# A change to a kernel

A Trainium2 kernel in Tile for eight cores. Each change is traced through the code before it is run; then its result is given, and at the end why.

## The inputs

From the reference program:

~~~python
kernel_name = 'mk_seq_postln_d2_jaxref_r8_84590e'
~~~

The reference program's inputs, by name, type and shape, before any split over the cores:

~~~text
L0_attn_x: bfloat16 [4, 1024, 128]
L0_attn_wq: bfloat16 [128, 1024]
L0_attn_wk_down: bfloat16 [128, 64]
L0_attn_wv_down: bfloat16 [128, 64]
L0_attn_wk_up: bfloat16 [32, 128]
L0_attn_wv_up: bfloat16 [32, 128]
L0_attn_wo: bfloat16 [1024, 128]
L0_ffn_rhs: bfloat16 [128, 128]
L1_attn_W_KQV: bfloat16 [384, 128]
L1_attn_W_O: bfloat16 [128, 128]
L1_ffn_W1: bfloat16 [512, 128]
L1_ffn_b1: bfloat16 [512]
L1_ffn_W2: bfloat16 [128, 512]
L1_ffn_b2: bfloat16 [128]
~~~

## The kernel

This version passes the check below. Parts that the changes do not touch are left out, as marked.

~~~python
import numpy as np
import concourse.bass as bass
import concourse.tile as tile
from concourse import mybir
from concourse.libnrt import (
    TRN2_NUM_CORES_PER_NODE,
    PhysicalAddress,
    get_dma_mask_from_physical,
    logical_to_physical_core_id,
)
BF = mybir.dt.bfloat16
F32 = mybir.dt.float32
ACTF = mybir.ActivationFunctionType
ALU = mybir.AluOpType
AX = mybir.AxisListType
ENG = mybir.EngineType
NODE = TRN2_NUM_CORES_PER_NODE
EPS = 1e-5
MAGIC = 12582912.0
GROUPS = [list(range(8))]
def input_shard_spec():
    return {}
def _phys_of(node_parity):
    return [logical_to_physical_core_id(lg, node_parity, trn_type="TRN2") for lg in range(NODE)]
def _bits(mask):
    return [e for e in range(16) if mask >> e & 1]
def _tables():
# ... lines 28 to 33 left out
    mask[0] = np.concatenate([np.tile(own, (1, 2)), np.tile(strict, (1, 2))], axis=0)
    mask[1] = np.concatenate([np.tile(own, (1, 2)), np.tile(own, (1, 2))], axis=0)
# ... lines 36 to 39 left out
    fr = np.tile(fr, (16, 1))
# ... lines 41 to 43 left out
    for p in range(128):
        qsel[p, (p // 8) % 4] = 1.0
    bsel = np.repeat(np.eye(4, dtype=np.float32)[:, :, None], 128, axis=2).astype(bf)
    return bsel, mask.astype(bf), cs.astype(bf), qsel.astype(bf)
LAT = {
    ("PE", "DVE"): 200, ("PE", "ACT"): 200, ("PE", "POOL"): 200, ("DVE", "PE"): 178, ("ACT", "PE"): 176, ("POOL", "PE"): 170,
    ("ACT", "DVE"): 155, ("DVE", "ACT"): 170, ("DVE", "DVE"): 127, ("POOL", "DVE"): 75, ("DVE", "POOL"): 155,
    ("POOL", "POOL"): 100, ("PE", "PE"): 0, ("ACT", "ACT"): 0, ("POOL", "ACT"): 100, ("ACT", "POOL"): 155,
}
class Op:
    def __init__(self, eng, dur, fn, deps, acq, rel, ready, bias):
        self.eng, self.dur, self.fn, self.acq, self.rel, self.ready, self.bias = eng, dur, fn, acq, rel, ready, bias
        self.deps = [d if isinstance(d, tuple) else (d, None) for d in deps if d is not None]
        self.users = []
        self.rank = None
class Hold:
    def __init__(self, kind):
        self.kind, self.slot, self.left = kind, None, 0
class Planner:
    def __init__(self, slots):
        self.ops = []
        self.slots = {k: list(range(n)) for k, n in slots.items()}
    def op(self, eng, dur, fn, *deps, acq=None, rel=None, ready=0, bias=0):
        o = Op(eng, dur, fn, deps, acq, rel, ready, bias)
        if rel is not None:
            rel.left += 1
        for d, _ in o.deps:
            d.users.append(o)
        self.ops.append(o)
        return o
    def lat(self, d, o, extra):
        return LAT[(d.eng, o.eng)] if extra is None else extra
    def run(self):
        for o in reversed(self.ops):
            best = 0
            for u in o.users:
                for d, e in u.deps:
                    if d is o:
                        best = max(best, u.rank + self.lat(o, u, e))
            o.rank = best + o.dur + o.bias
        free = {}
        waiting = {}
        for o in self.ops:
            waiting.setdefault(o.eng, []).append(o)
            free[o.eng] = 0
        for o in self.ops:
            o.end = None
        t, left = 0, len(self.ops)
        releases = []
        while left:
            progressed = False
            nxt = []
            for r in list(releases):
                if r[0] <= t:
                    r[1].left -= 1
                    if r[1].left == 0:
                        self.slots[r[1].kind].append(r[1].slot)
                        self.slots[r[1].kind].sort()
                    releases.remove(r)
                else:
                    nxt.append(r[0])
            for eng, lst in waiting.items():
                if free[eng] > t:
                    nxt.append(free[eng])
                    continue
                cand = []
                for o in lst:
                    if any(d.end is None for d, _ in o.deps):
                        continue
                    rt = max([o.ready] + [d.end + self.lat(d, o, e) for d, e in o.deps])
                    if rt > t:
                        nxt.append(rt)
                        continue
                    if o.acq is not None and not self.slots[o.acq.kind]:
                        continue
                    cand.append(o)
                if cand:
                    o = max(cand, key=lambda c: c.rank)
                    lst.remove(o)
                    if o.acq is not None:
                        o.acq.slot = self.slots[o.acq.kind].pop(0)
                    o.fn()
                    o.start, o.end = t, t + o.dur
                    free[eng] = o.end
                    if o.rel is not None:
                        releases.append((o.end + 180, o.rel))
                        nxt.append(o.end + 180)
                    nxt.append(o.end)
                    left -= 1
                    progressed = True
            if not progressed:
                t = min(n for n in nxt if n > t)
def kernel(tc: tile.TileContext, ins: dict, outs: list) -> None:
# ... lines 137 to 143 left out
    ins = {k: v[tuple(slice(None) for _ in v.shape)] for k, v in ins.items()}
    pools = []
    def pool(**kw):
        g = tc.tile_pool(**kw)
        pools.append(g)
        return g.__enter__()
    K = pool(name="konst", bufs=1)
    W = pool(name="work", bufs=4)
    PP = pool(name="probs", bufs=6)
    PS = pool(name="psum", bufs=1, space=bass.MemoryType.PSUM)
    s_tiles = [PS.tile([128, 2, 512], F32, tag=f"S{i}", name=f"S{i}") for i in range(3)]
    acc_t = PS.tile([128, 512], F32, tag="acc", name="acc")
    mt_t = PS.tile([128, 512], F32, tag="mt", name="mt")
    V, A, G, T = nc.vector, nc.scalar, nc.gpsimd, nc.tensor
    def as_bf(ap):
        return ap.bitcast(BF)
    def acopy(dst, src):
        A.activation(dst, src, ACTF.Copy)
    def mm(o, l, r, start=True, stop=True, skip=False):
        T.matmul(o, lhsT=l, rhs=r, start=start, stop=stop, skip_group_check=skip)
    pid_s = nc.sync.partition_id()
    par_s, bat_s = pid_s % 2, pid_s // 2
    pid_a = nc.scalar.partition_id()
    par_a, bat_a = pid_a % 2, pid_a // 2
    x = ins["L0_attn_x"]
    xk = K.tile([128, 8, 128], BF, name="xk")
    xv = x.rearrange("b (kb r two) d -> b two r kb d", two=2, r=64)
    ident = K.tile([128, 128], BF, name="ident")
    wq = K.tile([128, 1024], BF, name="wq")
    wku = K.tile([32, 128], BF, name="wku")
    wvu = K.tile([32, 128], BF, name="wvu")
    wkd = K.tile([128, 64], BF, name="wkd")
    wvd = K.tile([128, 64], BF, name="wvd")
    xres = K.tile([128, 4, 128], BF, name="xres")
    wo = K.tile([128, 8, 128], BF, name="wo")
    rhs = K.tile([128, 128], BF, name="rhs")
    wkqv = K.tile([128, 3, 128], BF, name="wkqv")
    wo1 = K.tile([128, 128], BF, name="wo1")
    w1 = K.tile([128, 4, 128], BF, name="w1")
    w2 = K.tile([128, 512], BF, name="w2")
    b1r = K.tile([4, 128], BF, name="b1r")
    bsel = K.tile([4, 4, 128], BF, name="bsel")
    b2 = K.tile([1, 128], BF, name="b2")
    maskt = K.tile([128, 128], BF, name="maskt")
    csT = K.tile([128, 2, 2, 4, 128], BF, name="csT")
    qself = K.tile([128, 4], BF, name="qself")
    A.dma_start(out=wq[:], in_=ins["L0_attn_wq"][:, :])
    nc.sync.dma_start(out=xk[0:64, 0:2], in_=xv[bass.ds(bat_s, 1), bass.ds(par_s, 1), :, 0:2, :])
    A.dma_start(out=xk[64:128, 0:2], in_=xv[bass.ds(bat_a, 1), bass.ds(1 - par_a, 1), :, 0:2, :])
    nc.sync.dma_start(out=xk[0:64, 2:8], in_=xv[bass.ds(bat_s, 1), bass.ds(par_s, 1), :, 2:8, :])
    A.dma_start(out=xk[64:128, 2:8], in_=xv[bass.ds(bat_a, 1), bass.ds(1 - par_a, 1), :, 2:8, :])
    G.memset(ident[:], 1.0)
    G.affine_select(
        out=ident[:], in_=ident[:], pattern=[[1, 128]], compare_op=ALU.is_equal, fill=0.0, base=0, channel_multiplier=-1
    )
    G.dma_start(out=wku[:], in_=ins["L0_attn_wk_up"][:, :])
    G.dma_start(out=wkd[:], in_=ins["L0_attn_wk_down"][:, :])
    G.dma_start(out=wvd[:], in_=ins["L0_attn_wv_down"][:, :])
    nc.sync.dma_start(out=maskt[:], in_=t_mask[bass.ds(par_s, 1), :, :])
    nc.sync.dma_start(out=wvu[:], in_=ins["L0_attn_wv_up"][:, :])
    nc.sync.dma_start(out=rhs[:], in_=ins["L0_ffn_rhs"][:, :])
    nc.sync.dma_start(out=wo[:], in_=ins["L0_attn_wo"].rearrange("(h k) d -> k h d", h=8))
    xrv = x.rearrange("b (c r two) d -> b two r c d", two=2, r=128)
    nc.sync.dma_start(out=xres[:], in_=xrv[bass.ds(bat_s, 1), bass.ds(par_s, 1), :, :, :])
    nc.sync.dma_start(out=wkqv[:], in_=ins["L1_attn_W_KQV"].rearrange("(k e) d -> e k d", k=3))
    nc.sync.dma_start(out=wo1[:], in_=ins["L1_attn_W_O"][:, :])
    nc.sync.dma_start(out=qself[:], in_=t_qsel[:, :])
    for half, dyn in ((0, par_s), (1, 1 - par_s)):
        nc.sync.dma_start(out=csT[:, half], in_=t_cs[bass.ds(dyn, 1), :, :, :, :])
    nc.sync.dma_start(out=w1[:], in_=ins["L1_ffn_W1"].rearrange("(b f) e -> f b e", b=4))
    nc.sync.dma_start(out=w2[:], in_=ins["L1_ffn_W2"][:, :])
    nc.sync.dma_start(out=b1r[:], in_=ins["L1_ffn_b1"].rearrange("(b f) -> b f", b=4))
    nc.sync.dma_start(out=b2[:], in_=ins["L1_ffn_b2"].unsqueeze(0))
    nc.sync.dma_start(out=bsel[:], in_=t_bsel[:, :, :])
    pd = [K.tile([128, 2, 2, 256], BF, name=f"pd{i}") for i in range(4)]
    v0 = K.tile([128, 8, 2, 33], BF, name="v0")
    v1 = K.tile([128, 8, 16, 9], BF, name="v1")
    neghalf = K.tile([128, 1], F32, name="neghalf")
    ones_f = K.tile([128, 128], F32, name="ones_f")
    ones_b = K.tile([1, 128], BF, name="ones_b")
    x2T = K.tile([128, 4, 2, 128], BF, name="x2T")
    every = K.tile([128, 4, 8, 128], BF, name="every")
    for t in pd:
        G.memset(t[:, :, :, 0:64], 0.0)
    G.memset(v0[:, :, :, 32:33], 1.0)
    G.memset(neghalf[:], -0.5)
    G.memset(ones_f[:], 1.0)
    G.memset(ones_b[:], 1.0)
    G.memset(v1[:, :, :, 8:9], 1.0)
    G.memset(every[:], 0.0)
    P = Planner({"S": 3, "mt": 1})
    op = P.op
    def S(h):
        return s_tiles[h.slot]
    xT = K.tile([128, 8, 2, 64], BF, name="xT")
    wkuT = K.tile([128, 32], BF, name="wkuT")
    wqT = K.tile([128, 8, 128], BF, name="wqT")
    wqk = K.tile([128, 4, 2, 2, 32], BF, name="wqk")
    wkd4 = K.tile([128, 2, 2, 32], BF, name="wkd4")
    for dup in range(2):
        op("POOL", 150, lambda dup=dup: G.tensor_copy(wkd4[:, :, dup, :], wkd[:].rearrange("p (g l) -> p g l", g=2)), ready=4300)
    wkd_op = P.ops[-1]
    hq = Hold("S")
    def f():
        for h in range(8):
            T.transpose(as_bf(S(hq)[:, h // 4, 128 * (h % 4) // 2 : 128 * (h % 4) // 2 + 64]), wq[:, h * 128 : (h + 1) * 128], ident[:])
    o_wqT = op("PE", 856, f, acq=hq, ready=3200)
    hk = Hold("mt")
    o_kuT = op("PE", 107, lambda: T.transpose(as_bf(mt_t[:, 0:16]), wku[:], ident[0:32, 0:32]), acq=hk, ready=3300)
    c_kuT = op("DVE", 85, lambda: V.tensor_copy(wkuT[:], as_bf(mt_t[:, 0:16])), o_kuT, rel=hk)
    c_wq0 = op("DVE", 331, lambda: V.tensor_copy(wqT[:, 0:4].rearrange("p a b -> p (a b)"), as_bf(S(hq)[:, 0, 0:256])), o_wqT, rel=hq)
    c_wq1 = op("ACT", 478, lambda: acopy(wqT[:, 4:8].rearrange("p a b -> p (a b)"), as_bf(S(hq)[:, 1, 0:256])), o_wqT, rel=hq)
    hx0 = Hold("S")
    def f():
        for i in range(2):
            T.transpose(as_bf(S(hx0)[:, 0, 64 * i : 64 * i + 64]), xk[:, i, :], ident[:])
    o_x0 = op("PE", 214, f, acq=hx0, ready=3800)
    c_x0 = op("DVE", 198, lambda: V.tensor_copy(xT[:, 0:2].rearrange("p a h r -> p (a h r)"), as_bf(S(hx0)[:, 0, 0:128])), o_x0, rel=hx0)
    hqk = Hold("S")
    def f():
        for h in range(8):
            mm(S(hqk)[:, 0, 32 * h : 32 * h + 32], wqT[:, h, :], wkuT[:])
    o_qk = op("PE", 216, f, c_wq0, c_wq1, c_kuT, acq=hqk)
    def qk_src():
        return S(hqk)[:, 0, 0:256].rearrange("p (g j l) -> p j g l", g=2, l=32)
    c_qk0 = op("DVE", 331, lambda: V.tensor_copy(wqk[:, :, :, 0, :], qk_src()), o_qk, rel=hqk)
    c_qk1 = op("ACT", 264, lambda: acopy(wqk[:, :, :, 1, :], qk_src()), o_qk, rel=hqk)
    hx1 = Hold("S")
    def f():
        for i in range(6):
            T.transpose(as_bf(S(hx1)[:, 0, 64 * i : 64 * i + 64]), xk[:, 2 + i, :], ident[:])
    o_x1 = op("PE", 642, f, acq=hx1, ready=4700)
    c_x1 = [
        op("ACT", 372, lambda: acopy(xT[:, 2:5].rearrange("p a h r -> p (a h r)"), as_bf(S(hx1)[:, 0, 0:192])), o_x1, rel=hx1),
        op("DVE", 460, lambda: V.tensor_copy(xT[:, 5:8].rearrange("p a h r -> p (a h r)"), as_bf(S(hx1)[:, 0, 192:384])), o_x1, rel=hx1),
    ]
    k0 = K.tile([128, 1024], BF, name="k0")
    q0 = K.tile([128, 4, 4, 128], BF, name="q0")
    K0, Q0, V0 = [None] * 4, [None] * 4, [None] * 4
    def proj0(c):
        xdep = [c_x0] if c == 0 else ([c_x1[0]] if c == 1 else c_x1)
        h1, h2 = Hold("mt" if c == 0 else "S"), Hold("S")
        on_act = c <= 1
        def b1_():
            return mt_t if c == 0 else S(h1)[:, 0, :]
        def f():
            t = b1_()
            mm(t[:, 0:256], wkd4[:].rearrange("p g u l -> p (g u l)"), xT[:, 2 * c : 2 * c + 2].rearrange("p a h r -> p (a h r)"))
            for i in range(2):
                mm(t[:, 256 + 64 * i : 320 + 64 * i], xT[:, 2 * c + i].rearrange("p h r -> p (h r)"), wvd[:])
        o = op("PE", 320, f, *xdep, wkd_op, acq=h1, ready=5100)
        e = "ACT" if on_act else "DVE"
        cp = acopy if on_act else V.tensor_copy
        K0[c] = op(e, 264 if on_act else 331, lambda: cp(k0[:, c * 256 : (c + 1) * 256], b1_()[:, 0:256]), o, rel=h1)
        V0[c] = op(
            e, 158 if on_act else 198,
            lambda: cp(v0[:, 2 * c : 2 * c + 2, :, 0:32], b1_()[:, 256:384].rearrange("p (a g l) -> p a g l", a=2, g=2)),
            o, rel=h1,
        )
        def f():
            for j in range(4):
                mm(
                    S(h2)[:, j // 2, 128 * (j % 2) : 128 * (j % 2) + 128],
                    wqk[:, j].rearrange("p g u l -> p (g u l)"),
                    xT[:, 2 * c : 2 * c + 2, 0, :],
                )
        o = op("PE", 428, f, *xdep, c_qk0, c_qk1, acq=h2)
        def qcp(cp, j2):
            return lambda: cp(q0[:, c, 2 * j2 : 2 * j2 + 2].rearrange("p j r -> p (j r)"), S(h2)[:, j2, 0:256])
        Q0[c] = [
            op("DVE", 331, qcp(V.tensor_copy, 0), o, rel=h2),
            op("ACT", 264, qcp(acopy, 1), o, rel=h2) if on_act else op("DVE", 331, qcp(V.tensor_copy, 1), o, rel=h2),
        ]
    for c in range(4):
        proj0(c)
    wvo = K.tile([128, 2, 128], BF, name="wvo")
    rhsq = K.tile([128, 128], BF, name="rhsq")
    rsc_b = K.tile([128, 128], F32, name="rsc_b")
    wvuT = K.tile([128, 32], BF, name="wvuT")
    rT = K.tile([128, 128], BF, name="rT")
    def vop(dur, fn, *deps, **kw):
        return op("DVE", dur, fn, *deps, **kw)
    def quantize_ops(src, dep, n, wd):
        am = W.tile([128, 1], F32, tag="am" + n, name="am")
        sc = W.tile([128, 1], F32, tag="sc" + n, name="sc")
        ri = W.tile([128, 1], F32, tag="ri" + n, name="ri")
        y = W.tile([128, 128], F32, tag="qy" + n, name="qy")
        q = W.tile([128, 128], BF, tag="qq" + n, name="qq")
        o = vop(202, lambda: V.tensor_reduce(am[:], src, axis=AX.X, op=ALU.max, apply_absolute_value=True), dep)
        o = osc = vop(69, lambda: V.tensor_scalar(sc[:], am[:], 1e-12, 1.0 / 127.0, op0=ALU.max, op1=ALU.mult), o)
        o = vop(75, lambda: V.reciprocal(ri[:], sc[:]), o)
        o = vop(196, lambda: V.tensor_scalar(y[:], src, ri[:, 0:1], MAGIC, op0=ALU.mult, op1=ALU.add), o)
        o = vop(135, lambda: V.tensor_scalar(y[:], y[:], MAGIC + 127.0, MAGIC - 127.0, op0=ALU.min, op1=ALU.max), o)
        o = vop(135, lambda: V.tensor_scalar(q[:], y[:], MAGIC, None, op0=ALU.subtract), o)
        return o, osc, sc, q
    hA = Hold("S")
    def f():
        T.transpose(as_bf(S(hA)[:, 0, 0:16]), wvu[:], ident[0:32, 0:32])
        T.transpose(as_bf(S(hA)[:, 0, 64:128]), rhs[:], ident[:])
    o = op("PE", 134, f, acq=hA, ready=6300)
    c_vu = vop(81, lambda: V.tensor_copy(wvuT[:], as_bf(S(hA)[:, 0, 0:16])), o, rel=hA)
    c_rT = vop(131, lambda: V.tensor_copy(rT[:], as_bf(S(hA)[:, 0, 64:128])), o, rel=hA)
    o_rq, o_rsc, rsc, rq = quantize_ops(rT[:], c_rT, "r", 0)
    dg = K.tile([128, 128], F32, name="dg")
    o_dg = op("POOL", 400, lambda: G.tensor_scalar(dg[:], ident[:], rsc[:, 0:1], None, op0=ALU.mult), o_rsc)
    hB = Hold("S")
    def f():
        for g in range(2):
            for h in range(4):
                mm(S(hB)[32 * h : 32 * h + 32, 0, 128 * g : 128 * g + 128], wvuT[:], wo[:, 4 * g + h, :], skip=True)
    o = op("PE", 323, f, c_vu, acq=hB, ready=7500)
    c_wvo = vop(331, lambda: V.tensor_copy(wvo[:].rearrange("p g d -> p (g d)"), S(hB)[:, 0, 0:256]), o, rel=hB)
    hC = Hold("S")
    def f():
        T.transpose(as_bf(S(hC)[:, 0, 0:64]), rq[:], ident[:])
        mm(S(hC)[:, 0, 128:256], ones_f[:], dg[:])
    o = op("PE", 533, f, o_rq, o_dg, acq=hC)
    c_rq = vop(131, lambda: V.tensor_copy(rhsq[:], as_bf(S(hC)[:, 0, 0:64])), o, rel=hC)
    c_rsc = vop(198, lambda: V.tensor_copy(rsc_b[:], S(hC)[:, 0, 128:256]), o, rel=hC)
    wT1 = K.tile([128, 5, 128], BF, name="wT1")
    wo1T = K.tile([128, 128], BF, name="wo1T")
    hD = Hold("S")
    def f():
        for i in range(4):
            T.transpose(as_bf(S(hD)[:, 0, 64 * i : 64 * i + 64]), wkqv[:, i, :] if i < 3 else wo1[:], ident[:])
    o = op("PE", 428, f, acq=hD, ready=8800)
    c_wT = vop(
        463, lambda: V.tensor_copy(wT1[:, 0:5:2, :], as_bf(S(hD)[:, 0, 0:192]).rearrange("p (a b) -> p a b", b=128)), o, rel=hD
    )
    c_wo1 = vop(131, lambda: V.tensor_copy(wo1T[:], as_bf(S(hD)[:, 0, 192:256])), o, rel=hD)
    c_rot = None
    for i in range(2):
        d2 = wT1[:, 2 * i + 1, :].rearrange("p (a two) -> p a two", two=2)
        s2 = wT1[:, 2 * i, :].rearrange("p (a two) -> p a two", two=2)
        op("POOL", 332, lambda d2=d2, s2=s2: G.tensor_scalar(d2[:, :, 0], s2[:, :, 1], -1.0, None, op0=ALU.mult), c_wT)
        c_rot = op("POOL", 176, lambda d2=d2, s2=s2: G.tensor_copy(d2[:, :, 1], s2[:, :, 0]), c_wT, (c_rot, 0) if c_rot else None)
    w1T = K.tile([128, 4, 128], BF, name="w1T")
    w2T = K.tile([128, 4, 128], BF, name="w2T")
    c_ffw = {}
    def ternary(key, src, dst, rdy):
        n = key
        rs = K.tile([128, 1], F32, name="rs" + n)
        th = K.tile([128, 3], F32, name="th" + n)
        lo = K.tile([128, 512], BF, name="lo" + n)
        hi = K.tile([128, 512], BF, name="hi" + n)
        wt = K.tile([128, 512], BF, name="wt" + n)
        o = vop(602, lambda: V.tensor_reduce(rs[:], src, axis=AX.X, op=ALU.add, apply_absolute_value=True), ready=rdy)
        h = Hold("mt")
        o = op("PE", 60, lambda: mm(mt_t[:, 0:1], ones_f[:], rs[:]), o, acq=h)
        o = vop(69, lambda: V.tensor_scalar(th[:, 0:1], mt_t[:, 0:1], 1.0 / 65536.0, 1e-8, op0=ALU.mult, op1=ALU.max), o, rel=h)
        o1 = vop(69, lambda: V.tensor_scalar(th[:, 1:2], th[:, 0:1], -0.5, None, op0=ALU.mult), o)
        o2 = vop(69, lambda: V.tensor_scalar(th[:, 2:3], th[:, 0:1], 0.5, None, op0=ALU.mult), o)
        o1 = vop(263, lambda: V.tensor_scalar(lo[:], src, th[:, 1:2], None, op0=ALU.is_lt), o1)
        o2 = vop(263, lambda: V.tensor_scalar(hi[:], src, th[:, 2:3], None, op0=ALU.is_gt), o2)
        o = vop(335, lambda: V.tensor_tensor(wt[:], hi[:], lo[:], op=ALU.subtract), o1, o2)
        h = Hold("mt")
        def f():
            for i in range(4):
                T.transpose(as_bf(mt_t[:, 64 * i : 64 * i + 64]), wt[:, i * 128 : (i + 1) * 128], ident[:])
        o = op("PE", 428, f, o, acq=h)
        c_ffw[key] = vop(331, lambda: V.tensor_copy(dst[:].rearrange("p a b -> p (a b)"), as_bf(mt_t[:, 0:256])), o, rel=h)
    ternary("w1", w1[:].rearrange("p a b -> p (a b)"), w1T, 12000)
    ternary("w2", w2[:], w2T, 12000)
    def layernorm_ops(src, dst, dep, n, psum=False, rel=None):
        st = W.tile([128, 6], F32, tag="st" + n, name="st")
        mv = W.tile([128, 2], F32, tag="mv" + n, name="mv")
        rs = W.tile([128, 1], F32, tag="rs" + n, name="rs")
        o = vop(202, lambda: V.bn_stats(st[:], src()), dep)
        o = vop(75, lambda: V.bn_aggr(mv[:], st[:]), o)
        def f():
            G.tensor_scalar(rs[:], mv[:, 1:2], EPS, None, op0=ALU.add)
            G.tensor_tensor(rs[:], rs[:], neghalf[:], op=ALU.pow)
        o = op("POOL", 790, f, o)
        return vop(
            319 if psum else 196,
            lambda: V.tensor_scalar(dst, src(), mv[:, 0:1], rs[:, 0:1], op0=ALU.subtract, op1=ALU.mult),
            o, rel=rel,
        )
    def through_psum(pe_dur, pe_fn, deps, dve_dur, dve_fn, ready=0):
        h = Hold("mt")
        o = op("PE", pe_dur, pe_fn, *deps, acq=h, ready=ready)
        return vop(dve_dur, dve_fn, o, rel=h)
    k1 = K.tile([128, 8, 2, 64], BF, name="k1")
    q1 = K.tile([128, 4, 4, 128], BF, name="q1")
    x2 = [K.tile([128, 128], BF, name=f"x2_{c}") for c in range(4)]
    x3b = [K.tile([128, 128], BF, name=f"x3b_{c}") for c in range(4)]
    x3T = K.tile([128, 4, 128], BF, name="x3T")
    yo = [K.tile([128, 128], BF, name=f"yo{c}") for c in range(4)]
    K1, Q1, V1, X3T = [None] * 4, [None] * 4, [None] * 4, [None] * 4
    same = _phys_of(0) == _phys_of(1)
    n_arms = NODE if same else 4 * NODE
    def arm_target(arm, r):
        ph = _phys_of(arm.node_id_4 & 1)[arm.logical - arm.logical % 8 + r]
        pa = PhysicalAddress.from_phys(ph)
        return pa, get_dma_mask_from_physical(arm.pa.phys, ph)
    def xchg_x2(c):
        for arm in tc.SwitchCoreId([ENG.Pool], n=n_arms):
            pa, mask = arm_target(arm, (arm.logical % 8) ^ 1)
            eng = _bits(mask)[:16]
            cc.remote_dma(
                x2T[:, c, 1, :], x2T[:, c, 0, :], remote_sem=cc.sems[c], pid=pa.pnc, routing_id=pa.rid,
                dma_engine_mask=sum(1 << e for e in eng),
            )
            cc.wait_inc(cc.sems[c], len(eng), acquire=[x2T[:, c, 1, :]])
    def send_out(c):
        for arm in tc.SwitchCoreId([ENG.Pool], n=n_arms):
            rank = arm.logical % 8
            if rank == 0:
                G.tensor_copy(every[:, c, 0, :], yo[c][:])
                cc.wait_inc(cc.sems[4 + c], 7 * 2, acquire=[every[:, c, :, :]])
            else:
                pa, mask = arm_target(arm, 0)
                eng = _bits(mask)
                eng = [eng[(2 * rank) % len(eng)], eng[(2 * rank + 1) % len(eng)]]
                cc.remote_dma(
                    every[:, c, rank, :], yo[c][:], remote_sem=cc.sems[4 + c], pid=pa.pnc, routing_id=pa.rid,
                    dma_engine_mask=sum(1 << e for e in eng),
                )
        ov = out.rearrange("b (c r p) d -> c r b (p d)", c=4, p=2)
        nc.sync.dma_start(out=ov[c], in_=every[:, c].rearrange("q (b p) d -> q b (p d)", p=2))
    def tail0(c, on, dep):
        onf = on[:].rearrange("p h l -> p (h l)")
        oT = W.tile([128, 2, 128], BF, tag="oT", name="oT")
        r1 = W.tile([128, 128], F32, tag="r1", name="r1")
        x1 = W.tile([128, 128], F32, tag="x1", name="x1")
        qT = W.tile([128, 128], BF, tag="qT", name="qT")
        f0 = W.tile([128, 128], F32, tag="f0", name="f0")
        def f():
            for i in range(2):
                T.transpose(as_bf(mt_t[:, 64 * i : 64 * i + 64]), onf[:, i * 128 : (i + 1) * 128], ident[:])
        o = through_psum(214, f, [dep], 198, lambda: V.tensor_copy(oT[:].rearrange("p a b -> p (a b)"), as_bf(mt_t[:, 0:128])))
        def f():
            for i in range(2):
                mm(mt_t[:, 0:128], oT[:, i, :], wvo[:, i, :], start=i == 0, stop=i == 1)
        o = through_psum(214, f, [o, c_wvo], 202, lambda: V.tensor_tensor(r1[:], mt_t[:, 0:128], xres[:, c, :], op=ALU.add))
        ox1 = layernorm_ops(lambda: r1[:], x1[:], o, "a")
        o, _, sc, q = quantize_ops(x1[:], ox1, "l", 0)
# ... lines 481 to 495 left out
        qa = W.tile([128, 128], BF, tag="qa", name="qa")
        qb = W.tile([128, 128], BF, tag="qb", name="qb")
        qs_ = W.tile([128, 128], BF, tag="qs", name="qs")
        h = Hold("mt")
        def f():
            for i in range(2):
                mm(mt_t[:, i * 128 : (i + 1) * 128], wT1[:, 2 + i, :], x2T[:, c, 0, :])
# ... lines 503 to 518 left out
        ta = W.tile([128, 2, 128], BF, tag="ta", name="ta")
        tb = W.tile([128, 2, 128], BF, tag="tb", name="tb")
        hk = Hold("mt")
        def f():
            for i in range(2):
                mm(mt_t[:, i * 256 : (i + 1) * 256], wT1[:, i, :], x2T[:, c].rearrange("p h r -> p (h r)"))
# ... lines 525 to 537 left out
        def f():
            for i in range(2):
                for h_ in range(2):
                    mm(
                        mt_t[64 * h_ : 64 * h_ + 64, i * 128 : (i + 1) * 128],
                        x2T[:, c, h_, 64 * i : 64 * i + 64], wT1[:, 4, :], skip=True,
                    )
# ... lines 545 to 548 left out
    def tail1a(c, on, dep):
        aT = W.tile([128, 128], BF, tag="aT", name="aT")
        r3 = W.tile([128, 128], F32, tag="r3", name="r3")
# ... lines 552 to 560 left out
        X3T[c] = through_psum(
            107, lambda: T.transpose(as_bf(mt_t[:, 0:64]), x3b[c][:], ident[:]), [o],
            131, lambda: V.tensor_copy(x3T[:, c, :], as_bf(mt_t[:, 0:64])),
        )
    def tail1b(c, last_scores, last_exp):
        h = Hold("S")
        g = W.tile([128, 4, 128], BF, tag="g", name="g")
        def f():
            t = S(h)[:, 0, :]
            mm(t, b1r[:], bsel[:].rearrange("p b r -> p (b r)"), skip=True)
            for b in range(4):
                mm(t[:, 128 * b : 128 * b + 128], w1T[:, b, :], x3T[:, c, :], start=False, skip=True)
        o = op("PE", 855, f, X3T[c], c_ffw["w1"], (last_scores, 0), acq=h)
        o = op("ACT", 480 + (1283 if c == 0 else 0), lambda: A.activation(g[:].rearrange("p b r -> p (b r)"), S(h)[:, 0, :], ACTF.Gelu), o, last_exp)
        def f():
            t = S(h)[:, 1, 0:128]
            mm(t, ident[:], x3b[c][:], stop=False)
            mm(t, ones_b[:], b2[:], start=False, stop=False)
            for b in range(4):
                mm(t, g[:, b, :], w2T[:, b, :], start=False, stop=b == 3)
        o = op("PE", 642, f, o, c_ffw["w2"])
        o = layernorm_ops(lambda: S(h)[:, 1, 0:128], yo[c][:], o, "d", psum=True, rel=h)
        op("POOL", 400, lambda: send_out(c), o)
    pd_use, pf_use = [None] * 4, [None] * 6
    counts = {"pd": 0, "pf": 0}
    state = {"sc": None, "exp": None}
    def batch(layer, c, jobs, diag, acc):
        h = Hold("S")
        box = {}
        def f_sc():
            s = S(h)
            if diag:
                for kb, lo, hi, o0, o1 in ((2 * c + 1, 64, 128, 0, 64), (2 * c, 0, 128, 64, 192)):
                    for i, (kT, heads, q, vs) in enumerate(jobs):
                        mm(s[:, i, 0:384].rearrange("p (u w) -> p u w", u=2)[:, :, o0:o1], kT(kb), q[:, :, lo:hi])
            else:
                for i, (kT, heads, q, vs, kb) in enumerate(jobs):
                    mm(s[:, i, :].rearrange("p (u w) -> p u w", u=4), kT(kb), q)
        kdeps = (K0 if layer == 0 else K1)[: c + 1]
        qdeps = (Q0 if layer == 0 else Q1)[c]
        vdeps = (V0 if layer == 0 else V1)[: c + 1]
        o_sc = op("PE", 520, f_sc, *kdeps, *qdeps, (state["sc"], 0) if state["sc"] else None, acq=h)
        state["sc"] = o_sc
        scale = 128.0**-0.5 if layer == 0 else 8.0**-0.5
        if diag:
            n = counts["pd"]
            counts["pd"] += 1
            p = pd[n % 4]
            prev = pd_use[n % 4]
            def f_exp():
                A.activation(p[:, :, :, 64:256], S(h)[:, :, 0:384].rearrange("p i (u w) -> p i u w", u=2), ACTF.Exp, scale=scale)
# ... lines 612 to 614 left out
        else:
            n = counts["pf"]
            counts["pf"] += 1
            p = PP.tile([128, 2, 4, 128], BF, tag="pf", name="pf")
            prev = pf_use[n % 6]
            def f_exp():
                A.activation(p[:].rearrange("p i u w -> p i (u w)"), S(h)[:], ACTF.Exp, scale=scale)
# ... lines 622 to 644 left out
    for layer in range(2):
        nh, l = ((8, 33), (16, 9))[layer]
        for c in range(4):
# ... lines 648 to 678 left out
            rec = W.tile([128, nh, 1], F32, tag=f"rec{layer}", name="rec")
            on = W.tile([128, nh, l - 1], BF, tag=f"on{layer}", name="on")
# ... lines 681 to 685 left out
                ),
                o,
            )
            (tail0, tail1a)[layer](c, on, prev_norm)
    for c in range(4):
        tail1b(c, state["sc"], state["exp"])
    with tc.collective(replica_groups=GROUPS, sems=8, shared_outs=[x2T[:, :, 1, :], every[:]]) as cc:
        with tc.manual_schedule(engines={ENG.PE, ENG.Activation, ENG.DVE, ENG.Pool}):
            P.run()
    for g in reversed(pools):
        g.__exit__(None, None, None)
~~~

## The check

Each version is built for the chip and then run in the instruction-level simulator with its race detector on. The run must end, and the outputs must be finite and agree with the reference within bounds. A version can fail by a data race, a semaphore race, a deadlock, NaN or inf, wrong values, a read of memory that it has not written, or a refusal by the build. The simulator fills memory that was never written with NaN and refuses most reads of bytes that still belong to an earlier tile. Tile gives a tile its slot at its first write; tiles of one tag take their slots in the order in which the code first writes them, while other ready work may be reordered; a deadlock over slots is found when the kernel is built. The race detector takes semaphore waits and drains, with what follows from them, as order. Queue order serves between TensorE's matmuls and transposes, except in the row-tile case below; on another engine it does not order a compute instruction's write after an earlier compute instruction's read, whatever the distance. It also counts as data races, when nothing orders them, two engines on one PSUM bank and 32-partition quadrant, reads included; two matmuls from different row tiles of one tiling mode into one bank and quadrant; and two Pool instructions in which different Q7 cores both read or both write the same 16 partitions, the cores being counted from each operand's start partition. A wait on an engine's compute instruction covers its earlier compute instructions. Most reads of SBUF or PSUM bytes last written under another tensor's name are refused, padding included.

## Change 1, to the kernel above

~~~diff
--- before.py
+++ after.py
@@ -45,6 +45,9 @@
         qsel[p, (p // 8) % 4] = 1.0
     bsel = np.repeat(np.eye(4, dtype=np.float32)[:, :, None], 128, axis=2).astype(bf)
     return bsel, mask.astype(bf), cs.astype(bf), qsel.astype(bf)
+def P_DESC(o):
+    fs = o.fn.__code__.co_freevars
+    return {n: c.cell_contents for n, c in zip(fs, o.fn.__closure__ or []) if n in ("c","layer","diag")}
 LAT = {
     ("PE", "DVE"): 200, ("PE", "ACT"): 200, ("PE", "POOL"): 200, ("DVE", "PE"): 178, ("ACT", "PE"): 176, ("POOL", "PE"): 170,
     ("ACT", "DVE"): 155, ("DVE", "ACT"): 170, ("DVE", "DVE"): 127, ("POOL", "DVE"): 75, ("DVE", "POOL"): 155,
@@ -53,6 +56,10 @@
 class Op:
     def __init__(self, eng, dur, fn, deps, acq, rel, ready, bias):
         self.eng, self.dur, self.fn, self.acq, self.rel, self.ready, self.bias = eng, dur, fn, acq, rel, ready, bias
+        self.alts = None
+        if isinstance(eng, dict):
+            self.alts, self.eng = eng, next(iter(eng))
+            self.dur = eng[self.eng]
         self.deps = [d if isinstance(d, tuple) else (d, None) for d in deps if d is not None]
         self.users = []
         self.rank = None
@@ -62,9 +69,10 @@
 class Planner:
     def __init__(self, slots):
         self.ops = []
+        self.bias = 0
         self.slots = {k: list(range(n)) for k, n in slots.items()}
-    def op(self, eng, dur, fn, *deps, acq=None, rel=None, ready=0, bias=0):
-        o = Op(eng, dur, fn, deps, acq, rel, ready, bias)
+    def op(self, eng, dur, fn, *deps, acq=None, rel=None, ready=0):
+        o = Op(eng, dur, fn, deps, acq, rel, ready, self.bias)
         if rel is not None:
             rel.left += 1
         for d, _ in o.deps:
@@ -80,12 +88,12 @@
                 for d, e in u.deps:
                     if d is o:
                         best = max(best, u.rank + self.lat(o, u, e))
-            o.rank = best + o.dur + o.bias
+            o.rank = best + o.dur
         free = {}
         waiting = {}
-        for o in self.ops:
-            waiting.setdefault(o.eng, []).append(o)
-            free[o.eng] = 0
+        for eng in ("PE", "DVE", "POOL", "ACT"):
+            waiting[eng] = [o for o in self.ops if eng == o.eng or (o.alts and eng in o.alts)]
+            free[eng] = 0
         for o in self.ops:
             o.end = None
         t, left = 0, len(self.ops)
@@ -118,11 +126,15 @@
                         continue
                     cand.append(o)
                 if cand:
-                    o = max(cand, key=lambda c: c.rank)
-                    lst.remove(o)
+                    o = max(cand, key=lambda c: c.rank + c.bias)
+                    for l in waiting.values():
+                        if o in l:
+                            l.remove(o)
+                    if o.alts:
+                        o.eng, o.dur = eng, o.alts[eng]
                     if o.acq is not None:
                         o.acq.slot = self.slots[o.acq.kind].pop(0)
-                    o.fn()
+                    o.fn(eng) if o.alts else o.fn()
                     o.start, o.end = t, t + o.dur
                     free[eng] = o.end
                     if o.rel is not None:
@@ -163,8 +175,6 @@
         T.matmul(o, lhsT=l, rhs=r, start=start, stop=stop, skip_group_check=skip)
     pid_s = nc.sync.partition_id()
     par_s, bat_s = pid_s % 2, pid_s // 2
-    pid_a = nc.scalar.partition_id()
-    par_a, bat_a = pid_a % 2, pid_a // 2
     x = ins["L0_attn_x"]
     xk = K.tile([128, 8, 128], BF, name="xk")
     xv = x.rearrange("b (kb r two) d -> b two r kb d", two=2, r=64)
@@ -187,11 +197,18 @@
     maskt = K.tile([128, 128], BF, name="maskt")
     csT = K.tile([128, 2, 2, 4, 128], BF, name="csT")
     qself = K.tile([128, 4], BF, name="qself")
+    warm = K.tile([1, 2], F32, name="warm")
+    V.memset(warm[:], 0.0)
     A.dma_start(out=wq[:], in_=ins["L0_attn_wq"][:, :])
+    A.activation(warm[:, 0:1], warm[:, 1:2], ACTF.Exp)
+    A.dma_start(out=wvu[:], in_=ins["L0_attn_wv_up"][:, :])
+    A.dma_start(out=rhs[:], in_=ins["L0_ffn_rhs"][:, :])
+    A.dma_start(out=wo[:], in_=ins["L0_attn_wo"].rearrange("(h k) d -> k h d", h=8))
+    A.dma_start(out=wkqv[:], in_=ins["L1_attn_W_KQV"].rearrange("(k e) d -> e k d", k=3))
     nc.sync.dma_start(out=xk[0:64, 0:2], in_=xv[bass.ds(bat_s, 1), bass.ds(par_s, 1), :, 0:2, :])
-    A.dma_start(out=xk[64:128, 0:2], in_=xv[bass.ds(bat_a, 1), bass.ds(1 - par_a, 1), :, 0:2, :])
+    nc.sync.dma_start(out=xk[64:128, 0:2], in_=xv[bass.ds(bat_s, 1), bass.ds(1 - par_s, 1), :, 0:2, :])
     nc.sync.dma_start(out=xk[0:64, 2:8], in_=xv[bass.ds(bat_s, 1), bass.ds(par_s, 1), :, 2:8, :])
-    A.dma_start(out=xk[64:128, 2:8], in_=xv[bass.ds(bat_a, 1), bass.ds(1 - par_a, 1), :, 2:8, :])
+    nc.sync.dma_start(out=xk[64:128, 2:8], in_=xv[bass.ds(bat_s, 1), bass.ds(1 - par_s, 1), :, 2:8, :])
     G.memset(ident[:], 1.0)
     G.affine_select(
         out=ident[:], in_=ident[:], pattern=[[1, 128]], compare_op=ALU.is_equal, fill=0.0, base=0, channel_multiplier=-1
@@ -200,12 +217,8 @@
     G.dma_start(out=wkd[:], in_=ins["L0_attn_wk_down"][:, :])
     G.dma_start(out=wvd[:], in_=ins["L0_attn_wv_down"][:, :])
     nc.sync.dma_start(out=maskt[:], in_=t_mask[bass.ds(par_s, 1), :, :])
-    nc.sync.dma_start(out=wvu[:], in_=ins["L0_attn_wv_up"][:, :])
-    nc.sync.dma_start(out=rhs[:], in_=ins["L0_ffn_rhs"][:, :])
-    nc.sync.dma_start(out=wo[:], in_=ins["L0_attn_wo"].rearrange("(h k) d -> k h d", h=8))
     xrv = x.rearrange("b (c r two) d -> b two r c d", two=2, r=128)
     nc.sync.dma_start(out=xres[:], in_=xrv[bass.ds(bat_s, 1), bass.ds(par_s, 1), :, :, :])
-    nc.sync.dma_start(out=wkqv[:], in_=ins["L1_attn_W_KQV"].rearrange("(k e) d -> e k d", k=3))
     nc.sync.dma_start(out=wo1[:], in_=ins["L1_attn_W_O"][:, :])
     nc.sync.dma_start(out=qself[:], in_=t_qsel[:, :])
     for half, dyn in ((0, par_s), (1, 1 - par_s)):
@@ -222,7 +235,7 @@
     ones_f = K.tile([128, 128], F32, name="ones_f")
     ones_b = K.tile([1, 128], BF, name="ones_b")
     x2T = K.tile([128, 4, 2, 128], BF, name="x2T")
-    every = K.tile([128, 4, 8, 128], BF, name="every")
+    every = [K.tile([128, 8, 128], BF, name=f"every{c}") for c in range(4)]
     for t in pd:
         G.memset(t[:, :, :, 0:64], 0.0)
     G.memset(v0[:, :, :, 32:33], 1.0)
@@ -230,9 +243,15 @@
     G.memset(ones_f[:], 1.0)
     G.memset(ones_b[:], 1.0)
     G.memset(v1[:, :, :, 8:9], 1.0)
-    G.memset(every[:], 0.0)
+    for t in every:
+        V.memset(t[:], 0.0)
     P = Planner({"S": 3, "mt": 1})
     op = P.op
+    def copy_op(n, dst, src, *deps, alts=("DVE", "ACT"), **kw):
+        durs = {"DVE": 65 + n, "ACT": 52 + 0.833 * n}
+        def f(eng):
+            (V.tensor_copy if eng == "DVE" else acopy)(dst() if callable(dst) else dst, src())
+        return op({e: int(durs[e]) for e in alts}, 0, f, *deps, **kw)
     def S(h):
         return s_tiles[h.slot]
     xT = K.tile([128, 8, 2, 64], BF, name="xT")
@@ -241,13 +260,13 @@
     wqk = K.tile([128, 4, 2, 2, 32], BF, name="wqk")
     wkd4 = K.tile([128, 2, 2, 32], BF, name="wkd4")
     for dup in range(2):
-        op("POOL", 150, lambda dup=dup: G.tensor_copy(wkd4[:, :, dup, :], wkd[:].rearrange("p (g l) -> p g l", g=2)), ready=4300)
+        op("DVE", 85, lambda dup=dup: V.tensor_copy(wkd4[:, :, dup, :], wkd[:].rearrange("p (g l) -> p g l", g=2)), ready=3900)
     wkd_op = P.ops[-1]
     hq = Hold("S")
     def f():
         for h in range(8):
             T.transpose(as_bf(S(hq)[:, h // 4, 128 * (h % 4) // 2 : 128 * (h % 4) // 2 + 64]), wq[:, h * 128 : (h + 1) * 128], ident[:])
-    o_wqT = op("PE", 856, f, acq=hq, ready=3200)
+    o_wqT = op("PE", 856, f, acq=hq, ready=3150)
     hk = Hold("mt")
     o_kuT = op("PE", 107, lambda: T.transpose(as_bf(mt_t[:, 0:16]), wku[:], ident[0:32, 0:32]), acq=hk, ready=3300)
     c_kuT = op("DVE", 85, lambda: V.tensor_copy(wkuT[:], as_bf(mt_t[:, 0:16])), o_kuT, rel=hk)
@@ -257,33 +276,36 @@
     def f():
         for i in range(2):
             T.transpose(as_bf(S(hx0)[:, 0, 64 * i : 64 * i + 64]), xk[:, i, :], ident[:])
-    o_x0 = op("PE", 214, f, acq=hx0, ready=3800)
+    o_x0 = op("PE", 214, f, acq=hx0, ready=4400)
     c_x0 = op("DVE", 198, lambda: V.tensor_copy(xT[:, 0:2].rearrange("p a h r -> p (a h r)"), as_bf(S(hx0)[:, 0, 0:128])), o_x0, rel=hx0)
     hqk = Hold("S")
     def f():
         for h in range(8):
-            mm(S(hqk)[:, 0, 32 * h : 32 * h + 32], wqT[:, h, :], wkuT[:])
-    o_qk = op("PE", 216, f, c_wq0, c_wq1, c_kuT, acq=hqk)
-    def qk_src():
-        return S(hqk)[:, 0, 0:256].rearrange("p (g j l) -> p j g l", g=2, l=32)
-    c_qk0 = op("DVE", 331, lambda: V.tensor_copy(wqk[:, :, :, 0, :], qk_src()), o_qk, rel=hqk)
-    c_qk1 = op("ACT", 264, lambda: acopy(wqk[:, :, :, 1, :], qk_src()), o_qk, rel=hqk)
+            for i in range(2):
+                mm(S(hqk)[:, i, 32 * h : 32 * h + 32], wqT[:, h, :], wkuT[:])
+    o_qk = op("PE", 432, f, c_wq0, c_wq1, c_kuT, acq=hqk)
+    def qk_src(i):
+        return S(hqk)[:, i, 0:256].rearrange("p (g j l) -> p j g l", g=2, l=32)
+    c_qk0 = op("DVE", 331, lambda: V.tensor_copy(wqk[:, :, :, 0, :], qk_src(0)), o_qk, rel=hqk)
+    c_qk1 = op("ACT", 264, lambda: acopy(wqk[:, :, :, 1, :], qk_src(1)), o_qk, rel=hqk)
     hx1 = Hold("S")
     def f():
         for i in range(6):
             T.transpose(as_bf(S(hx1)[:, 0, 64 * i : 64 * i + 64]), xk[:, 2 + i, :], ident[:])
-    o_x1 = op("PE", 642, f, acq=hx1, ready=4700)
+    o_x1 = op("PE", 642, f, acq=hx1, ready=6000)
     c_x1 = [
-        op("ACT", 372, lambda: acopy(xT[:, 2:5].rearrange("p a h r -> p (a h r)"), as_bf(S(hx1)[:, 0, 0:192])), o_x1, rel=hx1),
-        op("DVE", 460, lambda: V.tensor_copy(xT[:, 5:8].rearrange("p a h r -> p (a h r)"), as_bf(S(hx1)[:, 0, 192:384])), o_x1, rel=hx1),
+        copy_op(
+            128, xT[:, 2 * c : 2 * c + 2].rearrange("p a h r -> p (a h r)"),
+            lambda c=c: as_bf(S(hx1)[:, 0, 128 * (c - 1) : 128 * c]), o_x1, rel=hx1,
+        )
+        for c in range(1, 4)
     ]
     k0 = K.tile([128, 1024], BF, name="k0")
     q0 = K.tile([128, 4, 4, 128], BF, name="q0")
     K0, Q0, V0 = [None] * 4, [None] * 4, [None] * 4
     def proj0(c):
-        xdep = [c_x0] if c == 0 else ([c_x1[0]] if c == 1 else c_x1)
+        xdep = [c_x0] if c == 0 else [c_x1[c - 1]]
         h1, h2 = Hold("mt" if c == 0 else "S"), Hold("S")
-        on_act = c <= 1
         def b1_():
             return mt_t if c == 0 else S(h1)[:, 0, :]
         def f():
@@ -291,14 +313,10 @@
             mm(t[:, 0:256], wkd4[:].rearrange("p g u l -> p (g u l)"), xT[:, 2 * c : 2 * c + 2].rearrange("p a h r -> p (a h r)"))
             for i in range(2):
                 mm(t[:, 256 + 64 * i : 320 + 64 * i], xT[:, 2 * c + i].rearrange("p h r -> p (h r)"), wvd[:])
-        o = op("PE", 320, f, *xdep, wkd_op, acq=h1, ready=5100)
-        e = "ACT" if on_act else "DVE"
-        cp = acopy if on_act else V.tensor_copy
-        K0[c] = op(e, 264 if on_act else 331, lambda: cp(k0[:, c * 256 : (c + 1) * 256], b1_()[:, 0:256]), o, rel=h1)
-        V0[c] = op(
-            e, 158 if on_act else 198,
-            lambda: cp(v0[:, 2 * c : 2 * c + 2, :, 0:32], b1_()[:, 256:384].rearrange("p (a g l) -> p a g l", a=2, g=2)),
-            o, rel=h1,
+        o = op("PE", 320, f, *xdep, wkd_op, acq=h1, ready=4500)
+        K0[c] = copy_op(256, k0[:, c * 256 : (c + 1) * 256], lambda: b1_()[:, 0:256], o, rel=h1)
+        V0[c] = copy_op(
+            128, v0[:, 2 * c : 2 * c + 2, :, 0:32], lambda: b1_()[:, 256:384].rearrange("p (a g l) -> p a g l", a=2, g=2), o, rel=h1
         )
         def f():
             for j in range(4):
@@ -308,11 +326,11 @@
                     xT[:, 2 * c : 2 * c + 2, 0, :],
                 )
         o = op("PE", 428, f, *xdep, c_qk0, c_qk1, acq=h2)
-        def qcp(cp, j2):
-            return lambda: cp(q0[:, c, 2 * j2 : 2 * j2 + 2].rearrange("p j r -> p (j r)"), S(h2)[:, j2, 0:256])
         Q0[c] = [
-            op("DVE", 331, qcp(V.tensor_copy, 0), o, rel=h2),
-            op("ACT", 264, qcp(acopy, 1), o, rel=h2) if on_act else op("DVE", 331, qcp(V.tensor_copy, 1), o, rel=h2),
+            copy_op(
+                256, q0[:, c, 2 * j2 : 2 * j2 + 2].rearrange("p j r -> p (j r)"), lambda j2=j2: S(h2)[:, j2, 0:256], o, rel=h2
+            )
+            for j2 in range(2)
         ]
     for c in range(4):
         proj0(c)
@@ -340,9 +358,9 @@
     def f():
         T.transpose(as_bf(S(hA)[:, 0, 0:16]), wvu[:], ident[0:32, 0:32])
         T.transpose(as_bf(S(hA)[:, 0, 64:128]), rhs[:], ident[:])
-    o = op("PE", 134, f, acq=hA, ready=6300)
-    c_vu = vop(81, lambda: V.tensor_copy(wvuT[:], as_bf(S(hA)[:, 0, 0:16])), o, rel=hA)
-    c_rT = vop(131, lambda: V.tensor_copy(rT[:], as_bf(S(hA)[:, 0, 64:128])), o, rel=hA)
+    o = op("PE", 134, f, acq=hA, ready=5000)
+    c_vu = copy_op(32, wvuT[:], lambda: as_bf(S(hA)[:, 0, 0:16]), o, rel=hA)
+    c_rT = copy_op(128, rT[:], lambda: as_bf(S(hA)[:, 0, 64:128]), o, rel=hA)
     o_rq, o_rsc, rsc, rq = quantize_ops(rT[:], c_rT, "r", 0)
     dg = K.tile([128, 128], F32, name="dg")
     o_dg = op("POOL", 400, lambda: G.tensor_scalar(dg[:], ident[:], rsc[:, 0:1], None, op0=ALU.mult), o_rsc)
@@ -351,26 +369,26 @@
         for g in range(2):
             for h in range(4):
                 mm(S(hB)[32 * h : 32 * h + 32, 0, 128 * g : 128 * g + 128], wvuT[:], wo[:, 4 * g + h, :], skip=True)
-    o = op("PE", 323, f, c_vu, acq=hB, ready=7500)
-    c_wvo = vop(331, lambda: V.tensor_copy(wvo[:].rearrange("p g d -> p (g d)"), S(hB)[:, 0, 0:256]), o, rel=hB)
+    o = op("PE", 323, f, c_vu, acq=hB, ready=6600)
+    c_wvo = copy_op(256, wvo[:].rearrange("p g d -> p (g d)"), lambda: S(hB)[:, 0, 0:256], o, rel=hB)
     hC = Hold("S")
     def f():
         T.transpose(as_bf(S(hC)[:, 0, 0:64]), rq[:], ident[:])
         mm(S(hC)[:, 0, 128:256], ones_f[:], dg[:])
     o = op("PE", 533, f, o_rq, o_dg, acq=hC)
-    c_rq = vop(131, lambda: V.tensor_copy(rhsq[:], as_bf(S(hC)[:, 0, 0:64])), o, rel=hC)
-    c_rsc = vop(198, lambda: V.tensor_copy(rsc_b[:], S(hC)[:, 0, 128:256]), o, rel=hC)
+    c_rq = copy_op(128, rhsq[:], lambda: as_bf(S(hC)[:, 0, 0:64]), o, rel=hC)
+    c_rsc = copy_op(128, rsc_b[:], lambda: S(hC)[:, 0, 128:256], o, rel=hC)
     wT1 = K.tile([128, 5, 128], BF, name="wT1")
     wo1T = K.tile([128, 128], BF, name="wo1T")
     hD = Hold("S")
     def f():
         for i in range(4):
             T.transpose(as_bf(S(hD)[:, 0, 64 * i : 64 * i + 64]), wkqv[:, i, :] if i < 3 else wo1[:], ident[:])
-    o = op("PE", 428, f, acq=hD, ready=8800)
-    c_wT = vop(
-        463, lambda: V.tensor_copy(wT1[:, 0:5:2, :], as_bf(S(hD)[:, 0, 0:192]).rearrange("p (a b) -> p a b", b=128)), o, rel=hD
+    o = op("PE", 428, f, acq=hD, ready=9000)
+    c_wT = copy_op(
+        384, wT1[:, 0:5:2, :], lambda: as_bf(S(hD)[:, 0, 0:192]).rearrange("p (a b) -> p a b", b=128), o, rel=hD
     )
-    c_wo1 = vop(131, lambda: V.tensor_copy(wo1T[:], as_bf(S(hD)[:, 0, 192:256])), o, rel=hD)
+    c_wo1 = copy_op(128, wo1T[:], lambda: as_bf(S(hD)[:, 0, 192:256]), o, rel=hD)
     c_rot = None
     for i in range(2):
         d2 = wT1[:, 2 * i + 1, :].rearrange("p (a two) -> p a two", two=2)
@@ -402,8 +420,10 @@
                 T.transpose(as_bf(mt_t[:, 64 * i : 64 * i + 64]), wt[:, i * 128 : (i + 1) * 128], ident[:])
         o = op("PE", 428, f, o, acq=h)
         c_ffw[key] = vop(331, lambda: V.tensor_copy(dst[:].rearrange("p a b -> p (a b)"), as_bf(mt_t[:, 0:256])), o, rel=h)
+    P.bias = 20000
     ternary("w1", w1[:].rearrange("p a b -> p (a b)"), w1T, 12000)
     ternary("w2", w2[:], w2T, 12000)
+    P.bias = 0
     def layernorm_ops(src, dst, dep, n, psum=False, rel=None):
         st = W.tile([128, 6], F32, tag="st" + n, name="st")
         mv = W.tile([128, 2], F32, tag="mv" + n, name="mv")
@@ -449,18 +469,18 @@
         for arm in tc.SwitchCoreId([ENG.Pool], n=n_arms):
             rank = arm.logical % 8
             if rank == 0:
-                G.tensor_copy(every[:, c, 0, :], yo[c][:])
-                cc.wait_inc(cc.sems[4 + c], 7 * 2, acquire=[every[:, c, :, :]])
+                G.tensor_copy(every[c][:, 0, :], yo[c][:])
+                cc.wait_inc(cc.sems[4 + c], 7 * 2, acquire=[every[c][:]])
             else:
                 pa, mask = arm_target(arm, 0)
                 eng = _bits(mask)
                 eng = [eng[(2 * rank) % len(eng)], eng[(2 * rank + 1) % len(eng)]]
                 cc.remote_dma(
-                    every[:, c, rank, :], yo[c][:], remote_sem=cc.sems[4 + c], pid=pa.pnc, routing_id=pa.rid,
+                    every[c][:, rank, :], yo[c][:], remote_sem=cc.sems[4 + c], pid=pa.pnc, routing_id=pa.rid,
                     dma_engine_mask=sum(1 << e for e in eng),
                 )
         ov = out.rearrange("b (c r p) d -> c r b (p d)", c=4, p=2)
-        nc.sync.dma_start(out=ov[c], in_=every[:, c].rearrange("q (b p) d -> q b (p d)", p=2))
+        nc.sync.dma_start(out=ov[c], in_=every[c][:].rearrange("q (b p) d -> q b (p d)", p=2))
     def tail0(c, on, dep):
         onf = on[:].rearrange("p h l -> p (h l)")
         oT = W.tile([128, 2, 128], BF, tag="oT", name="oT")
@@ -566,21 +586,26 @@
         h = Hold("S")
         g = W.tile([128, 4, 128], BF, tag="g", name="g")
         def f():
-            t = S(h)[:, 0, :]
-            mm(t, b1r[:], bsel[:].rearrange("p b r -> p (b r)"), skip=True)
+            mm(S(h)[:, 0, :], b1r[:], bsel[:].rearrange("p b r -> p (b r)"), skip=True)
+        o = op("PE", 427, f, c_ffw["w1"], (last_scores, 0), (X3T[c], -600), acq=h)
+        def f():
             for b in range(4):
-                mm(t[:, 128 * b : 128 * b + 128], w1T[:, b, :], x3T[:, c, :], start=False, skip=True)
-        o = op("PE", 855, f, X3T[c], c_ffw["w1"], (last_scores, 0), acq=h)
-        o = op("ACT", 480 + (1283 if c == 0 else 0), lambda: A.activation(g[:].rearrange("p b r -> p (b r)"), S(h)[:, 0, :], ACTF.Gelu), o, last_exp)
-        def f():
-            t = S(h)[:, 1, 0:128]
-            mm(t, ident[:], x3b[c][:], stop=False)
-            mm(t, ones_b[:], b2[:], start=False, stop=False)
+                mm(S(h)[:, 0, 128 * b : 128 * b + 128], w1T[:, b, :], x3T[:, c, :], start=False, skip=True)
+        o = op("PE", 428, f, X3T[c], o)
+        t_ = lambda: S(h)[:, 1, 0:128]
+        def f():
+            mm(t_(), ident[:], x3b[c][:], stop=False)
+            mm(t_(), ones_b[:], b2[:], start=False, stop=False)
+        o2 = op("PE", 214, f, o)
+        o = op(
+            "ACT", 480 + (1283 if c == 0 else 0),
+            lambda: A.activation(g[:].rearrange("p b r -> p (b r)"), S(h)[:, 0, :], ACTF.Gelu), o, last_exp,
+        )
+        def f():
             for b in range(4):
-                mm(t, g[:, b, :], w2T[:, b, :], start=False, stop=b == 3)
-        o = op("PE", 642, f, o, c_ffw["w2"])
-        o = layernorm_ops(lambda: S(h)[:, 1, 0:128], yo[c][:], o, "d", psum=True, rel=h)
-        op("POOL", 400, lambda: send_out(c), o)
+                mm(t_(), g[:, b, :], w2T[:, b, :], start=False, stop=b == 3)
+        o = op("PE", 428, f, o, o2, c_ffw["w2"])
+        return layernorm_ops(t_, yo[c][:], o, "d", psum=True, rel=h)
     pd_use, pf_use = [None] * 4, [None] * 6
     counts = {"pd": 0, "pf": 0}
     state = {"sc": None, "exp": None}
@@ -599,7 +624,7 @@
         kdeps = (K0 if layer == 0 else K1)[: c + 1]
         qdeps = (Q0 if layer == 0 else Q1)[c]
         vdeps = (V0 if layer == 0 else V1)[: c + 1]
-        o_sc = op("PE", 520, f_sc, *kdeps, *qdeps, (state["sc"], 0) if state["sc"] else None, acq=h)
+        o_sc = op("PE", 450, f_sc, *kdeps, *qdeps, (state["sc"], 0) if state["sc"] else None, acq=h)
         state["sc"] = o_sc
         scale = 128.0**-0.5 if layer == 0 else 8.0**-0.5
         if diag:
@@ -686,10 +711,16 @@
                 ),
                 o,
             )
+            P.bias = 20000 if layer == 1 and c < 3 else 0
             (tail0, tail1a)[layer](c, on, prev_norm)
+            P.bias = 0
+    outs_ = []
     for c in range(4):
-        tail1b(c, state["sc"], state["exp"])
-    with tc.collective(replica_groups=GROUPS, sems=8, shared_outs=[x2T[:, :, 1, :], every[:]]) as cc:
+        P.bias = -3000 if c < 3 else 0
+        outs_.append(tail1b(c, state["sc"], state["exp"]))
+    for c in range(4):
+        op("POOL", 400, lambda c=c: send_out(c), outs_[c])
+    with tc.collective(replica_groups=GROUPS, sems=8, shared_outs=[x2T[:, :, 1, :]] + [e[:] for e in every]) as cc:
         with tc.manual_schedule(engines={ENG.PE, ENG.Activation, ENG.DVE, ENG.Pool}):
             P.run()
     for g in reversed(pools):
~~~

### Trace

1. The hunks, in diff order.
 a. `P_DESC` is added; no printed line calls it.
 b. `Op` takes a dict of engines (`alts`); `Planner.bias` replaces the `bias` argument of `op`, and bias now counts in the pick, not in the rank.
 c. `run` lists an op under each possible engine, removes it from all lists when issued, and calls `o.fn(eng)` for alternatives.
 d. `pid_a` is removed; both halves of `xk` load from the SP queue. `wvu`, `rhs`, `wo`, `wkqv` move to the ACT queue. `warm` [1,2] is new.
 e. `every` becomes four tiles [128,8,128], zeroed by VectorE.
 f. `copy_op` is added. The `wkd4` copies move from Pool to DVE, ready 3900.
 g. The `hqk` matmuls fill both banks of an S tile.
 h. `c_x1` becomes three copies; K0, V0, Q0, hA, hB, hC, hD copies become `copy_op`.
 i. Biases on `ternary`, `tail1a`, `tail1b`.
 j. `send_out`, `shared_outs` follow the split of `every`.
 k. `tail1b` is split into more PE ops; the sends are queued after the loop.

2. Planner mechanics. `waiting` has PE, DVE, POOL, ACT, the only engines in `LAT`. An alternative op starts as DVE and gets `o.eng, o.dur = eng, o.alts[eng]` on issue. Every pair needed is in `LAT` (DVE→PE 178, ACT→PE 176, PE→ACT 200). Is an op issued twice? `for l in waiting.values(): if o in l: l.remove(o)` excludes it. `op` no longer accepts `bias=`; no printed call passes it, and the left-out calls cannot be checked.

3. The planner calls `fn` in planned order, so the order of calls is program order, and a producer not named as a dependency could be issued after its reader. The `wkd4` pair is such a case: `wkd_op = P.ops[-1]` names only dup=1. The dup=0 op has no user, so its rank is only 85. Can proj0's matmul be issued before dup=0 is written? Timeline: PE takes `o_wqT` at 3150, ending 4006. `o_kuT` (ready 3300) runs 4006–4113. On DVE nothing is ready before 3900: `c_wq0` needs 4006+200, `c_kuT` needs 4113+200, and the ternary ops wait for 12000. At 3900 both dups are candidates; dup=1 runs 3900–3985. At 3985 dup=0 is the only candidate and runs to 4070. proj0 has `ready=4500` and also needs `c_x0`, whose PE op starts no earlier than 4400. Thus dup=0 is issued first, and Tile then makes the semaphore from the DVE write to the PE read.

4. The same pattern exists in the rotation: the Pool multiply by -1.0 has no user, and the low rank of 332. Its code is unchanged but times move. `c_wT` comes after PE at 9000 or later. Two such ops need 664 ns of idle Pool before `tail0(0)` uses `wT1` rows 1 and 3. `tail0(0)` first needs attention of chunk 0, a transpose, the wvo matmul, a layernorm (one Pool op of 790), then a quantize chain of six dependent DVE ops (about 800 ns plus 127 between each), and more. Pool has room there in the printed ops; the left-out lines of `batch` and `tail0` could add Pool work and cannot be counted.

5. Slots. The S tiles are 3 × 2 banks, plus `acc` and `mt`: 8 banks. Can a hold wait for another hold? The startup holds are released by copies that acquire nothing. `tail1b` acquires S in its bias matmul, after `c_ffw["w1"]`, `(last_scores, 0)` and `(X3T[c], -600)`. The code demands `d.end` set even with -600, so X3T is already issued. All scores are issued too, so no later batch needs S. What remains is Gelu after `last_exp`, and `c_ffw["w2"]`, which needs only mt. Each `tail1b` finishes and gives S back for the fourth. No cycle follows.

6. `hqk`: 16 matmuls, h=0..7, i=0,1, write cols 32h..32h+31 of bank i. Each is a group of its own and no later one accumulates, so clearing of bits does no harm. `qk_src(0)` and `qk_src(1)` read 0:256 of their own banks, fully written. DVE and ACT are now on different banks.

7. Bank conflicts from `copy_op`: K0[0] might go to DVE and V0[0] to ACT, both reading `mt_t`; the three `c_x1` copies share bank 0 of S(hx1). The Trainium skill's PSUM page says that two engines reading one bank and quadrant collide, and that the hardware does not arbitrate. Is there an order? Tile's bank tracker serialises any same-bank pair of two engines within a tensor, and each pair here lies in one tensor (`mt_t` or one S tile). The ordering follows program order, so it makes no cycle.

8. Indices of `c_x1`: c=1 reads fp32 cols 0:128, that is bf16 0:256, blocks i=0,1 = xk 2,3, and writes xT[2:4]. c=3 reads 256:384, blocks i=4,5 = xk 6,7, into xT[6:8]. `xdep = [c_x1[c-1]]` covers xT[2c:2c+2], all that proj0(c) reads. The comprehension binds `lambda c=c`; `lambda j2=j2` binds too. Shapes of V0 (2,2,32) and `wT1[:, 0:5:2, :]` (3,128) match their sources.

9. `tail1b`: bank 0 gets the b1 matmul with start, later four with `start=False` on 128-column parts. Other PE ops may intervene, but S(h) is held and a start clears bits only in its own bank, so the sum stays. Bank 1: the identity matmul starts, the b2 and g matmuls add; the last op depends on `o` (Gelu), `o2` and `c_ffw["w2"]`. Gelu reads bank 0 while `o2` writes bank 1. The order of the K=4 and K=128 matmuls inside bank 0 is the declared PE order, both from row 0. The sum is complete before layernorm.

10. `warm`: VectorE zeroes both columns, then ScalarE reads column 1 and writes column 0; exp(0)=1, and Tile orders the pair. The moved DMAs stay on HWDGE queues with the same shapes. `1 - par_s` is the same row choice as `1 - par_a`, with `bat_s` on SP's registers. All uses of `pid_a` printed are gone.

11. `every`: 4 × 2048 bytes per partition, as before. Could a peer's remote write land before the local VectorE memset? The memsets are traced before `tc.collective`, and every tile is listed in `shared_outs`, so they are prior accesses of listed memory when entry is signalled. Rank 0 writes `every[c][:, 0, :]`, waits for 7 × 2 = 14 on `cc.sems[4 + c]`; seven senders use two engines each, total 14. The copy also waits on `yo[c]`, a DVE result later than the memset. The SP read follows the acquire of `every[c][:]`. On other ranks the rows read are memset zeros.

12. Sends now have one common planned order on Pool on all cores. Could rank 0's wait block an exchange? Every send depends on `last_scores` of layer 1, chunk 3, which depends on K1 of all chunks and therefore on all `xchg_x2`. No core waits on rank 0 afterwards.

13. Tile slots: `g`, `std`, `mvd`, `rsd` have four tiles each for bufs=4, so reordering by bias needs no reuse. `pf` has six slots with `prev` bookkeeping, partly left out; scores stay chained through `state["sc"]`.

14. Weighing: no printed line gives a certain fault. The riskiest new access is proj0's read of `wkd4`, whose dup=0 half nothing names as a dependency; DVE's idle slot at 3985 against `ready=4500` closes it. Second is the split PSUM reading, closed by Tile's same-bank ordering. The remaining doubt lies in undeclared orders in left-out lines. The forecast is a pass.

Verdict before the run: it passes the check (chance of passing: 82 in 100).

### Result

The version passed the check.

## Why change 1 passed

A near version failed with a data race:

~~~text
concourse.bass_interp.WorkerRaceCondition: Worker process crashed during simulation: 1 (exit code 1)
Worker 1 raised bass_rust.RaceCondition: Multi-core race on every0_171: prior op issued by core 0, current op issued by core 3 (detected on core 0)
WRITE(every0_171) without proper synchronization with prior op WRITE(every0_171) which is core 0 Pool instruction #20, but this WRITE is only synchronized with core 0 Pool instructions through #4.
Prior Instruction I-424 :  PL Memset wait:S[DMAHOSTGEN0_88]>=16 out=[dt.bfloat16@every0_171_set:[[1024, 128], [1, 512]]] mode=Const constant=0  layer=timed_kernel
[cut]
~~~

From that version to this one:

~~~diff
--- before.py
+++ after.py
@@ -244,9 +244,8 @@
     G.memset(ones_b[:], 1.0)
     G.memset(v1[:, :, :, 8:9], 1.0)
+    for t in every:
+        V.memset(t[:], 0.0)
     P = Planner({"S": 3, "mt": 1})
     op = P.op
-    for i in range(4):
-        for j in range(2):
-            op("POOL", 435, lambda i=i, j=j: G.memset(every[i][:, 4 * j : 4 * j + 4], 0.0), ready=4600)
     def copy_op(n, dst, src, *deps, alts=("DVE", "ACT"), **kw):
         durs = {"DVE": 65 + n, "ACT": 52 + 0.833 * n}
~~~

The place most easily broken is the zeroing of `every`. Those tiles are written by other cores: ranks 1 to 7 push `every[c][:, rank, :]` into rank 0. Rank 0's own zeroing must therefore be ordered before each push.

Here `V.memset(t[:], 0.0)` stands before `with tc.collective(... shared_outs=[x2T[:, :, 1, :]] + [e[:] for e in every])`. Peers wait for the collective's ready signal, and the pass shows that their pushes are ordered after those memsets.

The near version instead queued `G.memset(every[i][:, 4 * j : 4 * j + 4], 0.0)` as planner ops, so they were issued by `P.run()` inside the collective. The message names exactly this pair: core 0's Pool memset, instruction #20, against a write by core 3 that is synchronized only through Pool #4. The memset's pattern `[1, 512]` is 4 rows of 128, one of the two halves; no offset is printed, which fits j=0, the half that holds row 3, where `send_out` on rank 3 writes.

No printed line orders core 3 after it: `xchg_x2` pairs a core only with `(arm.logical % 8) ^ 1`, so core 3 exchanges with core 2. The deciding rule, that a remote write needs synchronization with the receiver's earlier write, comes from the message.

On a chip a late memset could erase a delivered row (not run).

The trace in hindsight. The forecast was right. Step 11 decided it: the memsets are "traced before `tc.collective`" and every tile is in `shared_outs`, the ordering the near version lacked. Step 14 ranked `wkd4` as the riskiest access instead.

Step 11 is false in "waits for 7 × 2 = 14", and step 12 in "rank 0's wait": `cc.wait_inc` only declares the count by default, and the later SP read of `every[c]` is what waits. The total of 14 holds.

Steps 2, 4, 12 and 13 rested partly on left-out lines: calls that might pass `bias=`, Pool work in `batch` and `tail0`, how K1 depends on `xchg_x2`, and the `pf` bookkeeping. The pass settles in the simulator the doubt over undeclared orders for the planned schedule, and nothing about the chip.

To carry over. When the initialisation of a buffer that other cores write is moved, check that it stands before the `tc.collective` that lists the buffer in `shared_outs`, and not among the ops issued inside it.
